# A change to a kernel

A Trainium2 kernel in raw Bass. Each change is traced through the code before it is run; then its result is given, and at the end why.

## The inputs

The reference program's inputs, by name, type and shape:

~~~text
x: float32 [64, 32, 512]
itok_Bx16_0_63: int32 [64, 16]
itok_B_207_1644: int32 [64]
itok_B_0_7: int32 [64]
itok_B_0_23: int32 [64]
itok_B_4_50: int32 [64]
L0_cond_Wq: float32 [4096, 512]
L0_cond_Wk: float32 [1024, 512]
L0_cond_Wv: float32 [1024, 512]
L0_cond_Wo: float32 [512, 4096]
L0_cond_q_norm_w: float32 [128]
L0_cond_k_norm_w: float32 [128]
L0_cond_k_cache: float32 [64, 32, 8, 128]
L0_cond_v_cache: float32 [64, 32, 8, 128]
L1_cond_W: float32 [512, 512]
L1_cond_Wr: float32 [8, 512]
L1_cond_A: float32 [8, 16, 512]
L1_cond_B: float32 [8, 512, 16]
L2_cond_W: float32 [512, 512]
L2_cond_b: float32 [512]
L2_cond_lora_As: float32 [32, 512, 16]
L2_cond_lora_Bs: float32 [32, 16, 512]
L3_cond_A: float32 [64, 512, 16]
L3_cond_B: float32 [64, 16, 512]
~~~

## The kernel

This version passes the check below. Parts that the changes do not touch are left out, as marked.

~~~python
from contextlib import ExitStack
import numpy as np
import concourse.bass as bass
from concourse import mybir
from concourse.alu_op_type import AluOpType as ALU
ACT = mybir.ActivationFunctionType
AX = mybir.AxisListType
F32 = mybir.dt.float32
F32R = mybir.dt.float32r
I32 = mybir.dt.int32
U32 = mybir.dt.uint32
P = 128
B, S, D = 64, 32, 512
DC = D // P
TOK = B * S
TB = P // S
NT = TOK // P
HQ, HK, HD = 32, 8, 128
REP = HQ // HK
NPP, PSIZE, PAGES = 16, 32, 64
L = NPP * PSIZE
KEYS = L + S
KC = L // P
ROWS = REP * S
QUARTER = 4
SLICE = 512
NQ, NK, NV = HQ * HD // SLICE, HK * HD // SLICE, HK * HD // SLICE
NSL = NQ + NK + NV
HS = SLICE // HD
# ... lines 30 to 32 left out
HI_EARLY = 20
SPLIT_FROM = 6
HALF = HD // 2
# ... lines 36 to 43 left out
ER = E * R1
LOWS = TB * R2
CH = 8
# ... lines 47 to 51 left out
def at_least(engine, sem, value):
    if not (isinstance(value, int) and value <= 0):
        engine.wait_ge(sem, value)
# ... lines 55 to 58 left out
def decoder(nc, x_t, x_rows, w_qkv, wo_t, q_norm_w, k_norm_w, inv_freq, k_pages, v_rows, block_table, seqlens,
            lang, slot2, slot3, w1_t, wr_a_t, b1_rows, w2_t, bias2, a2_rows, b2_rows, b3_rows, a3_rows, out):
    with ExitStack() as whole:
        def sem(name):
            return whole.enter_context(nc.semaphore(name))
        ident = whole.enter_context(nc.sbuf_tensor("ident", [P, P], F32))
# ... lines 65 to 71 left out
        q_dram = nc.dram_tensor("q_spill", (B, HD, HQ * S), F32, kind="Internal").ap()
        k_dram = nc.dram_tensor("k_spill", (B, HD, HK * S), F32, kind="Internal").ap()
        v_dram = nc.dram_tensor("v_spill", (TOK, HK * HD), F32, kind="Internal").ap()
        o_dram = nc.dram_tensor("o_spill", (B, HD, HQ * S), F32, kind="Internal").ap()
        with ExitStack() as ctx:
            def sb(name, shape, dt=F32):
                return ctx.enter_context(nc.sbuf_tensor(name, shape, dt))
            q_start = nc.sbuf_base
            q_t = sb("q_t", [P, 2, HK, ROWS])
# ... lines 81 to 86 left out
            pages = sb("pages", [P, B * NPP], I32)
            page_row = sb("page_row", [P, B * KC], I32)
            in_page_i = sb("in_page_i", [P, 1], I32)
            key_index = sb("key_index", [P, L])
# ... lines 91 to 94 left out
            def load_keys(sp, b, par):
                sp.dma_start(k_t[:, par, NPP].rearrange("p g n -> p (g n)"),
                             k_dram[bass.ds(b, 1)].rearrange("b d n -> (b d) n")).then_inc(qk_in[par], 16)
                _, page = nc.values_load_multi_w_load_instructions(
                    pages[0:1, bass.ds(b * NPP, NPP)], engines=[mybir.EngineType.SP], min_val=0,
                    max_val=PAGES - 1, skip_runtime_bounds_check_because="the table names pages of the cache")
                for i in range(NPP):
                    sp.dma_start(k_t[:, par, i].rearrange("p g n -> p (g n)"),
                                 k_pages[bass.ds(page[i], 1)].rearrange("b d n -> (b d) n")).then_inc(qk_in[par], 16)
            def load_queries(sp, b, par):
                sp.dma_start(q_t[:, par].rearrange("p g n -> p (g n)"),
                             q_dram[bass.ds(b, 1)].rearrange("b d n -> (b d) n")).then_inc(qk_in[par], 16)
            def name_values(b, par):
                nc.gpsimd.tensor_add(v_row[:, par], page_row[:, bass.ds(b * KC, KC)],
                                     in_page_i[:, :].broadcast_to([P, KC])).then_inc(v_named, 1)
            def gather_values(pool, par):
                for c in range(KC):
                    pool.indirect_dma_start(
                        out=v_c[:, par, c], out_offset=None, in_=v_rows[:, :],
                        in_offset=bass.IndirectOffsetOnAxis(ap=v_row[:, par, c:c + 1], axis=0)).then_inc(v_in[par], 16)
            raw = nc.alloc_sbuf_tensor_at("raw", [P, 2, TB * CH * S], F32, offset=q_start)
            place = [k_start]
            def after(name, shape, halves=""):
                at, n = place[0], int(np.prod(shape[1:])) * 4
# ... lines 119 to 125 left out
            bias = after("bias", [P, D])
# ... lines 127 to 137 left out
            def load_chunk(sp, t, c):
                src = o_dram[bass.ds(t * TB, TB), :, c * CH * S:(c + 1) * CH * S]
                sp.dma_start(raw[:, c % 2].rearrange("p (b n) -> p b n", b=TB), src.rearrange("b d n -> d b n"))\
                    .then_inc(raw_in[c], 16)
            def load_x(sp, t):
                sp.dma_start(x1[:, :], x_rows[bass.ds(t * P, P), :]).then_inc(x_rows_in, 16)
# ... lines 144 to 149 left out
            def load_weights(sp):
                sp.dma_start(w1[:, :, :], w1_t).then_inc(w_small_in, 16)
                sp.dma_start(w2[:, :, :], w2_t).then_inc(w_small_in, 16)
                sp.dma_start(bias[:, :], bias2.partition_broadcast(P)).then_inc(w_small_in, 16)
            stored = [sem("stored0"), sem("stored1")]
            loads = (load_keys, load_queries, name_values, gather_values)
            project(nc, sem, ident, *tables, q_t, k_t, v_c, v_named, wo_early, wo_start, stored, loads, x_t, w_qkv, q_norm_w, k_norm_w,
                    inv_freq, block_table, seqlens, q_dram, k_dram, v_dram)
            attend(nc, sem, ident, *tables, q_t, k_t, v_c, qk_in, v_in, v_named, wo_early, wo_in, lo_early, hi_early,
                   hi_early_done, early_split, stored, o_stored, loads, load_chunk, load_first, wo_t, v_dram, o_dram)
        buffers = (raw, wo_late, lo_late, w1, w1_lo, w2, w2_lo, wr_a, b1, bias, x1, up, down2, low_t)
        finish(nc, sem, ident, wo_early, wo_in, lo_early, hi_early, early_split, o_stored, buffers, q_start, early_bytes,
               raw_in, x_rows_in, w_small_in, load_chunk, load_x, load_late, load_weights, lang, slot2, slot3, a2_rows, b2_rows, b3_rows, a3_rows, out)
# ... lines 163 to 170 stand in the diff
        def part(buffer, start, shape, dt=F32):
            names = " ".join(f"d{i}" for i in range(len(shape) - 1))
            sizes = {f"d{i}": n for i, n in enumerate(shape[1:])}
            n = int(np.prod(shape[1:]))
            ap = buffer[:, start:start + n]
            ap = ap if dt == F32 else ap.bitcast(dt)
            return ap.rearrange(f"p ({names}) -> p {names}", **sizes)
        TRIG = NT * HALF
# ... lines 179 to 181 left out
        X_RAW = 2 * DC * QUARTER * P
        x_raw = part(k_halves[0], 0, [P, 2, DC, QUARTER * P])
        freq = part(k_halves[0], X_RAW, [P, HALF])
        seq_i = part(k_halves[0], X_RAW + HALF, [P, B], I32)
        pos = part(k_halves[0], X_RAW + HALF + B, [P, NT])
        in_page = part(k_halves[0], X_RAW + HALF + B + NT, [P, 1])
        smalls = X_RAW + HALF + B + NT + 1
        eps = part(k_halves[0], smalls, [P, 1])
        sumsq, rms, rstd = (part(k_halves[0], smalls + 1 + i * 2 * HS, [P, 2, HS]) for i in range(3))
        w_raw = part(k_halves[1], 0, [P, 2, DC, SLICE])
        part_s = part(k_halves[1], 2 * DC * SLICE, [P, HS, HD])
        norm_q = part(k_halves[0], smalls + 1 + 6 * HS, [P, HD])
        norm_k = part(k_halves[0], smalls + 1 + 6 * HS + HD, [P, HD])
        tabs = [part(v_flat, i * NT * HD, [P, NT, HD]) for i in range(4)]
        straight, crossed = {"q": tabs[0], "k": tabs[1]}, {"q": tabs[2], "k": tabs[3]}
        part_c = part(q_t[:, 0].rearrange("p g n -> p (g n)"), 0, [P, 2, HS, HD])
        roped = part(q_t[:, 1].rearrange("p g n -> p (g n)"), 0, [P, 2, HS, HD])
        x_hi = nc.alloc_sbuf_tensor_at("x_hi", [P, DC, TOK], F32R, offset=wo_start)
        stage = part(wo_flat, DC * TOK, [P, 2, QUARTER * SLICE])
        x_lo = sb("x_lo", [P, DC, TOK], F32R)
        w_hi = sb("w_hi", [P, 2, DC, SLICE], F32R)
        w_lo = sb("w_lo", [P, 2, DC, SLICE], F32R)
# ... lines 204 to 225 stand in the diff
        ident_done = sem("ident_done")
        table_step = sem("table_step")
        angles_done = sem("angles_done")
        trig_done = sem("trig_done")
        minus_done = sem("minus_done")
        straight_q_done, crossed_q_done = sem("straight_q_done"), sem("crossed_q_done")
        tables_k = sem("tables_k")
        x_hi_done = sem("x_hi_done")
        x_split = sem("x_split")
        w_hi_done = sem("w_hi_done")
        w_split = sem("w_split")
        mm_done = sem("mm_done")
        squared = sem("squared")
        summed = sem("summed")
        rooted = sem("rooted")
        rstd_done = sem("rstd_done")
        drained = sem("drained")
        straight_done = sem("straight_done")
        crossed_done = sem("crossed_done")
        roped_done = sem("roped_done")
# ... lines 246 to 310 stand in the diff
                pool.wait_ge(ident_done, 1)
                nc.gpsimd.affine_select(out=ident[:, :], in_=ident[:, :], compare_op=ALU.not_equal, fill=1.0,
                                        base=0, pattern=[[-1, P]], channel_multiplier=1).then_inc(ident_done, 1)
                pool.wait_ge(ident_done, 2)
                for i in range(TB):
                    nc.gpsimd.iota(in_page_i[PSIZE * i:PSIZE * (i + 1), :], [[0, 1]], base=0, channel_multiplier=1)\
                        .then_inc(iota_done, 1)
# ... lines 318 to 328 stand in the diff
                        .then_inc(w_split, 1)
                def table(to, trig, w, done):
                    nc.gpsimd.tensor_mul(to, trig[:, :, :], w.unsqueeze(1).broadcast_to([P, NT, HALF])).then_inc(done, 1)
                def key_table(k):
                    if k == 1:
                        pool.wait_ge(straight_q_done, 2)
                    if k % 2:
                        pool.wait_ge(tables_k, k)
                    to, trig, w = ((straight["k"][:, :, 0:HALF], cos, norm_k[:, 0:HALF]),
                                   (cos, cos, norm_k[:, HALF:HD]),
# ... lines 339 to 378 stand in the diff
                pool.wait_ge(v_named, 2)
                for par in range(2):
                    gather_values(pool, par)
            @block.scalar
# ... lines 383 to 442 stand in the diff
                def link(ins):
# ... lines 444 to 451 stand in the diff
                for i in range(TB):
                    q = slice(PSIZE * i, PSIZE * (i + 1))
                    last = nc.vector.tensor_scalar(pos[q, :], seq_f[q, i::TB], in_page[q, 0:1], None, ALU.add)
# ... lines 455 to 479 stand in the diff
                                                    op0=ALU.add, op1=ALU.add))
                nc.vector.tensor_scalar(angle, angle, PI_IN, -PI_IN, ALU.min, ALU.max).then_inc(angles_done, 1)
# ... lines 482 to 567 stand in the diff
    UNITS = 2 * HK
    PAIRS = B // 2
    BANK = 512
    CUT = 9
    CHUNKS = KC + 1
    LOW = 2
    OWN_AT = P - S
    with ExitStack() as ctx:
        def sb(name, shape, dt=F32):
            return ctx.enter_context(nc.sbuf_tensor(name, shape, dt))
        def ps(name, shape):
            return ctx.enter_context(nc.psum_tensor(name, shape, F32))
        v_own = sb("v_own", [P, 2, HK * HD])
# ... lines 581 to 588 left out
        s_run = s_bank[:, BANK - CUT * PSIZE:BANK - CUT * PSIZE + KEYS]
# ... lines 590 to 592 left out
        def chunk(c):
            return slice(c * P, (c + 1) * P) if c < KC else slice(KEYS - P, KEYS)
# ... lines 595 to 604 left out
        normed = sem("weights_normed")
# ... lines 606 to 608 left out
        summed = sem("values_summed")
# ... lines 610 to 612 left out
        def over_pairs(engine, emit, tail):
            for p in range(PAIRS):
                emit(p, p == 0)
            tail(PAIRS)
        with nc.Block() as block:
            @block.sync
            def _(sp):
                def load_v_own(b, par):
                    at_least(sp, summed, (b - 1) * HK)
                    sp.dma_start(v_own[OWN_AT:P, par], v_dram[bass.ds(b * S, S), :]).then_inc(v_own_in[par], 16)
                def store(b, par):
                    sp.wait_ge(o_out, b * HK + HK)
                    sp.dma_start(o_dram[bass.ds(b, 1)].rearrange("b d n -> (b d) n"),
                                 o_t[:, par].rearrange("p g n -> p (g n)")).then_inc(o_stored[par], 16)
                def emit(p):
# ... lines 628 to 656 left out
            def _(pool):
# ... lines 658 to 664 left out
                def emit(p):
                    for par in range(2):
                        b = p * 2 + par
                        pool.wait_ge(summed, (b - 1) * HK)
                        name_values(b, par)
                        pool.wait_ge(own_padded, 2)
                        pool.wait_ge(v_named, b + 1)
                        gather_values(pool, par)
                        if SPLIT_FROM <= b < SPLIT_FROM + HI_EARLY:
                            split_weights(b - SPLIT_FROM)
# ... lines 675 to 689 left out
                def emit(p, first):
                    for j in range(UNITS):
                        n = p * UNITS + j
                        if not (first and j < 2):
                            pt_evacuate(n - 2, j % 2)
                        if not (first and j < 4):
                            o_evacuate(n - 4, p if j >= 4 else p - 1, (j - 4) % UNITS)
                        act.wait_ge(masked, n + 1)
                        nc.scalar.activation(probs[:, j % 4], probs[:, j % 4], ACT.Exp, scale=-1.0,
                                             bias=neg_max[:, j % 2:j % 2 + 1],
                                             accum_out=row_sum[:, j % 2:j % 2 + 1]).then_inc(weighed, 1)
# ... lines 701 to 714 left out
                def invert(n, i):
                    dve.wait_ge(weighed, n + 1)
                    nc.vector.reciprocal(inv_sum[:, i:i + 1], row_sum[:, i:i + 1]).then_inc(inverted, 1)
# ... lines 718 to 777 left out
                def turn(n, j):
                    i = j % 2
                    at_least(pe, pt_a_out, n - 1)
                    at_least(pe, pt_b_out, n - 1)
                    pe.wait_ge(normed, n + 1)
                    for c in range(CHUNKS):
                        bank, at = (pt_a, c) if c < LOW else (pt_b, c - LOW)
                        last = pe.transpose(bank[i][:, at * ROWS:(at + 1) * ROWS], probs[:, j % 4, chunk(c)], ident[:, :])
                    last.then_inc(turned, 1)
                def emit(p, first):
                    for j in range(UNITS):
                        n = p * UNITS + j
                        score(n, p, j)
                        if not (first and j < 3):
                            weigh_values(n - 3, p if j >= 3 else p - 1, (j - 3) % UNITS)
                        if not (first and j < 1):
                            turn(n - 1, (j - 1) % UNITS)
# ... lines 795 to 802 left out
def finish(nc, sem, ident, wo_early, wo_in, lo_early, hi_early, early_split, o_stored, buffers, early_start, early_bytes,
# ... lines 804 to 806 left out
    with ExitStack() as ctx:
        def sb(name, shape, dt=F32):
            return ctx.enter_context(nc.sbuf_tensor(name, shape, dt))
        def ps(name, shape):
            return ctx.enter_context(nc.psum_tensor(name, shape, F32))
        raw, wo_late, lo_late, w1, w1_lo, w2, w2_lo, wr_a, b1, bias, x1, up, down2, low_t = buffers
# ... lines 813 to 821 left out
        x_t = nc.alloc_sbuf_tensor_at("x_t", [P, DC, P], F32, offset=ends[1])
# ... lines 823 to 847 left out
        turn = ps("turn", [P, D])
# ... lines 849 to 867 left out
        PIECES = range(FIRST_PIECE, HQ // WO_PIECE)
# ... lines 869 to 901 left out
                def store(t):
                    sp.wait_ge(x4_done, t + 1)
                    sp.dma_start(out[bass.ds(t * P, P), :], x[:, :]).then_inc(out_stored, 16)
# ... lines 905 to 961 left out
                def upper(t, c):
                    k = t * NCH + c
                    act.wait_ge(raw_in[c], 16 * t + 16)
                    at_least(act, chunk_done, k - 1)
                    nc.scalar.activation(o_hi[:, c % 2].rearrange("p h (b s) -> p b h s", s=S),
                                         raw[:, c % 2].rearrange("p (b h s) -> p b h s", b=TB, s=S), ACT.Copy)\
                        .then_inc(o_hi_done, 1)
# ... lines 969 to 1016 left out
                def lower(t, c):
                    k = t * NCH + c
                    dve.wait_ge(o_hi_done, k + 1)
                    nc.vector.tensor_tensor(o_lo[:, c % 2].rearrange("p h (b s) -> p b h s", s=S),
                                            raw[:, c % 2].rearrange("p (b h s) -> p b h s", b=TB, s=S),
                                            o_hi[:, c % 2].bitcast(F32).rearrange("p h (b s) -> p b h s", s=S),
                                            ALU.subtract).then_inc(o_split, 1)
# ... lines 1024 to 1230 left out
~~~

## The check

Each version is built for the chip and then run in the instruction-level simulator with its race detector on. The run must end, and the outputs must be finite and agree with the reference within bounds. A version can fail by a data race, a semaphore race, a deadlock, NaN or inf, wrong values, a read of memory that it has not written, or a refusal by the build. The simulator fills memory that was never written with NaN and refuses most reads of bytes that still belong to an earlier tile.

## Change 1, to the kernel above

~~~diff
--- before.py
+++ after.py
@@ -163,8 +163,12 @@
 def project(nc, sem, ident, seq_f, pages, page_row, in_page_i, key_index, q_t, k_t, v_c, v_named, wo_early, wo_start, stored, loads,
             x_t, w_qkv, q_norm_w, k_norm_w, inv_freq, block_table, seqlens, q_dram, k_dram, v_dram):
     MM_BANKS = 4
-    PAIRS = NSL // 2
-    PS = 2 * NT
+    ORDER = [NQ + NK, *range(NQ + NK), *range(NQ + NK + 1, NSL)]
+    KIND = ["q" if i < NQ else "k" if i < NQ + NK else "v" for i in ORDER]
+    TILES = NSL * NT
+    GROUPS = NT // QUARTER
+    QKS = (NQ + NK) * NT
+    assert KIND[0] == KIND[-1] == "v" and "v" not in KIND[1:-1]
     with ExitStack() as ctx:
         def sb(name, shape, dt=F32):
             return ctx.enter_context(nc.sbuf_tensor(name, shape, dt))
@@ -204,22 +208,25 @@
         minus_norm = sb("minus_norm", [P, 2, HALF])
         squares = sb("squares", [P, 2, HS, HD])
         normed = sb("normed", [P, 2, HS, HD])
-        stage_flat = stage.rearrange("p i n -> p (i n)")
-        angle, turns, reduced = (part(stage_flat, i * TRIG, [P, NT, HALF]) for i in range(3))
-        key_i = part(stage_flat, 3 * TRIG, [P, L], I32)
+        angle, turns = (buf[:, :, :, :].rearrange("p i h d -> p (i h d)").rearrange("p (t n) -> p t n", n=HALF)
+                        for buf in (squares, normed))
+        reduced = part(q_t[:, 0].rearrange("p g n -> p (g n)"), 0, [P, NT, HALF])
+        key_i = part(q_t[:, 1].rearrange("p g n -> p (g n)"), 0, [P, L], I32)
         cos, sin = straight["k"][:, :, HALF:HD], crossed["k"][:, :, HALF:HD]
         acc = [ctx.enter_context(nc.psum_tensor(f"acc{i}", [P, SLICE], F32)) for i in range(MM_BANKS)]
         flip = [ctx.enter_context(nc.psum_tensor(f"flip{i}", [P, SLICE], F32)) for i in range(2)]
         load_keys, load_queries, name_values, gather_values = loads
         PIECES = [(0, 1), (1, 2)] + [(t, t + 2) for t in range(2, NT, 2)]
         X_DONE = [sum(hi <= QUARTER * (q + 1) for _, hi in PIECES) for q in range(NT // QUARTER)]
-        LATE = {2: 4, 4: 5, 5: 6, 7: 7, 8: 8}
-        KEY_TABLES = [NT + 2, NT + 5, NT + 8, NT + 11]
+        LATE = {1: 4, 3: 5, 5: 6, 7: 7, 9: 8}
+        SINES_AT = (8, 10)
         def piece(k):
             lo, hi = PIECES[k]
             q = lo // QUARTER
             return slice(lo * P, hi * P), q, slice((lo - q * QUARTER) * P, (hi - q * QUARTER) * P)
         angles_in, consts_in = sem("angles_in"), sem("consts_in")
+        x_first = sem("x_first")
+        w_first = [sem(f"w_first{c}") for c in range(DC)]
         x_in = [sem("x_in0"), sem("x_in1")]
         w_in = [sem("w_in0"), sem("w_in1")]
         iota_done = sem("iota_done")
@@ -246,65 +253,73 @@
         flipped = sem("flipped")
         staged_qk = sem("staged_qk")
         staged_v = sem("staged_v")
-        KIND = ["q"] * (NQ // 2) + ["k"] * (NK // 2) + ["v"] * (NV // 2)
-        QKS = (NQ + NK) * NT
-        def over_pairs(engine, emit):
-            emit(0, "q", None)
-            with engine.Fori(1, NQ // 2) as p:
-                emit(p, "q", "q")
-            for p in range(NQ // 2, PAIRS):
-                emit(p, KIND[p], KIND[p - 1])
+        def kind(n):
+            return KIND[n // NT] if 0 <= n < TILES else None
+        def is_qk(n):
+            return kind(n) in ("q", "k")
+        def qk_before(n):
+            return min(max(n - NT, 0), QKS)
+        def v_before(n):
+            return min(n, NT) + max(n - NT - QKS, 0)
+        def group_of(n):
+            return n // QUARTER
+        def w_landed(engine, s):
+            engine.wait_ge(w_in[s % 2], 16 * (s // 2 + s % 2))
+        def acc_of(n):
+            return acc[n % MM_BANKS]
         with nc.Block() as block:
             @block.sync
             def _(sp):
+                half = QUARTER * P // 2
+                sp.dma_start(x_raw[:, 0, :, 0:half], x_t[0][:, :, 0:half]).then_inc(x_first, 16)
+                for c in range(DC):
+                    sp.dma_start(w_raw[:, 0, c], w_qkv[ORDER[0]][:, c]).then_inc(w_first[c], 16)
+                sp.dma_start(x_raw[:, 0, :, half:2 * half], x_t[0][:, :, half:2 * half]).then_inc(x_in[0], 16)
+                sp.dma_start(x_raw[:, 1], x_t[1]).then_inc(x_in[1], 16)
                 sp.dma_start(seq_i, seqlens.partition_broadcast(P)).then_inc(angles_in, 16)
                 sp.dma_start(freq, inv_freq.partition_broadcast(P)).then_inc(angles_in, 16)
-                sp.dma_start(w_raw[:, 0], w_qkv[0]).then_inc(w_in[0], 16)
-                sp.dma_start(x_raw[:, 0], x_t[0]).then_inc(x_in[0], 16)
+                sp.dma_start(w_raw[:, 1], w_qkv[ORDER[1]]).then_inc(w_in[1], 16)
                 sp.dma_start(norm_q, q_norm_w.partition_broadcast(P)).then_inc(consts_in, 16)
                 sp.dma_start(norm_k, k_norm_w.partition_broadcast(P)).then_inc(consts_in, 16)
                 sp.dma_start(pages[:, :], block_table.partition_broadcast(P)).then_inc(consts_in, 16)
-                sp.dma_start(x_raw[:, 1], x_t[1]).then_inc(x_in[1], 16)
-                sp.dma_start(w_raw[:, 1], w_qkv[1]).then_inc(w_in[1], 16)
                 for q in range(2, NT // QUARTER):
                     sp.wait_ge(x_split, X_DONE[q - 2])
                     sp.dma_start(x_raw[:, q % 2], x_t[q]).then_inc(x_in[q % 2], 16)
                 def first_batch(par):
                     if par == 0:
                         for i in range(2):
-                            sp.wait_ge(stored[i], 16 * (NQ + NK) * (NT // QUARTER) // 2)
+                            sp.wait_ge(stored[i], 16 * (NSL - 1) * GROUPS // 2)
                         sp.wait_ge(x_split, len(PIECES))
                         sp.wait_ge(flipped, QKS)
                         sp.wait_ge(tables_k, 4)
-                    else:
                         sp.wait_ge(w_split, DC * NSL)
                     load_keys(sp, par, par)
                     load_queries(sp, par, par)
-                def emit(p, kind, before):
-                    for par in range(2):
-                        s = p * 2 + par
-                        if kind != "v":
-                            sp.wait_ge(w_split, DC * s + DC)
-                            sp.dma_start(w_raw[:, par], w_qkv[bass.ds(s + 2, 1)].rearrange("a p c n -> (a p) c n")
-                                         if not isinstance(s, int) else w_qkv[s + 2]).then_inc(w_in[par], 16)
-                        for g in range(NT // QUARTER):
-                            buf = stage[:, g % 2]
-                            if kind == "v":
-                                sp.wait_ge(staged_v, NT * s - QKS + QUARTER * (g + 1))
-                                n = s - NQ - NK
-                                dst = v_dram[g * QUARTER * P:(g + 1) * QUARTER * P, n * SLICE:(n + 1) * SLICE]
-                                sp.dma_start(dst.rearrange("(t p) n -> p t n", p=P),
-                                             buf.rearrange("p (t n) -> p t n", n=SLICE)).then_inc(stored[g % 2], 16)
-                            else:
-                                sp.wait_ge(staged_qk, NT * s + QUARTER * (g + 1))
-                                to, n = (q_dram, s) if kind == "q" else (k_dram, s - NQ)
-                                b0 = g * QUARTER * TB
-                                dst = to[b0:b0 + QUARTER * TB, :, bass.ds(n * HS * S, HS * S)]
-                                sp.dma_start(dst.rearrange("b d n -> d b n"),
-                                             buf.rearrange("p (b n) -> p b n", n=HS * S)).then_inc(stored[g % 2], 16)
-                            if kind == "v" and g == 1:
-                                first_batch(par)
-                over_pairs(sp, emit)
+                def follow_weights(s):
+                    if s + 2 < NSL:
+                        sp.wait_ge(w_split, DC * s + DC)
+                        sp.dma_start(w_raw[:, s % 2], w_qkv[ORDER[s + 2]]).then_inc(w_in[s % 2], 16)
+                def store(s, g):
+                    buf, i = stage[:, g % 2], ORDER[s]
+                    last = (s * GROUPS + g + 1) * QUARTER
+                    if KIND[s] == "v":
+                        sp.wait_ge(staged_v, v_before(last))
+                        at = (i - NQ - NK) * SLICE
+                        dst = v_dram[g * QUARTER * P:(g + 1) * QUARTER * P, at:at + SLICE]
+                        sp.dma_start(dst.rearrange("(t p) n -> p t n", p=P),
+                                     buf.rearrange("p (t n) -> p t n", n=SLICE)).then_inc(stored[g % 2], 16)
+                    else:
+                        sp.wait_ge(staged_qk, qk_before(last))
+                        to, at = (q_dram, i * HS * S) if KIND[s] == "q" else (k_dram, (i - NQ) * HS * S)
+                        dst = to[g * QUARTER * TB:(g + 1) * QUARTER * TB, :, at:at + HS * S]
+                        sp.dma_start(dst.rearrange("b d n -> d b n"),
+                                     buf.rearrange("p (b n) -> p b n", n=HS * S)).then_inc(stored[g % 2], 16)
+                for s in range(NSL):
+                    follow_weights(s)
+                    for g in range(GROUPS):
+                        store(s, g)
+                        if s == NSL - 1 and g < 2:
+                            first_batch(g)
             @block.gpsimd
             def _(pool):
                 nc.gpsimd.memset(ident[:, :], 0.0).then_inc(ident_done, 1)
@@ -318,11 +333,15 @@
                 pool.wait_ge(iota_done, TB)
                 nc.gpsimd.iota(key_i[:, :], [[1, L]], base=0, channel_multiplier=0).then_inc(iota_done, 1)
                 pool.wait_ge(iota_done, TB + 1)
-                nc.gpsimd.tensor_copy(key_index[:, :], key_i)
+                nc.gpsimd.tensor_copy(key_index[:, :], key_i).then_inc(iota_done, 1)
                 for c in (1, 3):
                     pool.wait_ge(w_hi_done, c + 1)
                     nc.gpsimd.tensor_sub(w_lo[:, 0, c], w_raw[:, 0, c], w_hi[:, 0, c].bitcast(F32)).then_inc(w_split, 1)
-                def split(s, par, c):
+                def split(s, c):
+                    par = s % 2
+                    if c == 0:
+                        w_landed(pool, s)
+                        at_least(pool, mm_done, NT * (s - 1))
                     nc.gpsimd.tensor_copy(w_hi[:, par, c], w_raw[:, par, c]).then_inc(w_hi_done, 1)
                     pool.wait_ge(w_hi_done, DC * s + c + 1)
                     nc.gpsimd.tensor_sub(w_lo[:, par, c], w_raw[:, par, c], w_hi[:, par, c].bitcast(F32))\
@@ -339,40 +358,34 @@
                                    (crossed["k"][:, :, 0:HALF], sin, minus_norm[:, 1]),
                                    (sin, sin, norm_k[:, 0:HALF]))[k]
                     table(to, trig, w, tables_k)
+                for c in range(DC):
+                    split(1, c)
                 pool.wait_ge(minus_done, 2)
-                pool.wait_ge(trig_done, 1)
                 pool.wait_ge(consts_in, 16 * 3)
+                pool.wait_ge(trig_done, 2)
                 table(crossed["q"][:, :, 0:HALF], sin, minus_norm[:, 0], crossed_q_done)
                 table(crossed["q"][:, :, HALF:HD], sin, norm_q[:, 0:HALF], crossed_q_done)
                 pool.wait_ge(crossed_q_done, 2)
-                pool.wait_ge(trig_done, 2)
-                def emit(p, kind, before):
-                    if kind == "k":
+                for k in range(4):
+                    key_table(k)
+                def cross(n):
+                    m, i, t = qk_before(n), n % 2, n % NT
+                    if m == (NQ * NT):
                         pool.wait_ge(tables_k, 4)
-                    for j in range(PS):
-                        n = p * PS + j
-                        par, t = j // NT, j % NT
-                        s = p * 2 + par + 1
-                        splits = t in (3, 6, 9, 12) and not (kind == "v" and par == 1)
-                        if splits and t == 3:
-                            pool.wait_ge(w_in[1 - par], 16 * p + 16 if par == 0 else 16 * p + 32)
-                            at_least(pool, mm_done, NT * (s - 1))
-                        lag = kind if j >= 2 else before
-                        if lag in ("q", "k"):
-                            m, i = n - 2, j % 2
-                            pool.wait_ge(drained, m + 1)
-                            at_least(pool, roped_done, m - 1)
-                            cr = crossed[lag]
-                            for lo, hi in ((0, HALF), (HALF, 0)):
-                                last = nc.gpsimd.tensor_mul(
-                                    part_c[:, i, :, lo:lo + HALF], normed[:, i, :, hi:hi + HALF],
-                                    cr[:, (j - 2) % NT, lo:lo + HALF].unsqueeze(1).broadcast_to([P, HS, HALF]))
-                            last.then_inc(crossed_done, 1)
-                        if splits:
-                            split(s, 1 - par, t // 3 - 1)
-                        if before is None and j in KEY_TABLES:
-                            key_table(KEY_TABLES.index(j))
-                over_pairs(pool, emit)
+                    pool.wait_ge(drained, m + 1)
+                    at_least(pool, roped_done, m - 1)
+                    cr = crossed[kind(n)]
+                    for lo, hi in ((0, HALF), (HALF, 0)):
+                        last = nc.gpsimd.tensor_mul(
+                            part_c[:, i, :, lo:lo + HALF], normed[:, i, :, hi:hi + HALF],
+                            cr[:, t, lo:lo + HALF].unsqueeze(1).broadcast_to([P, HS, HALF]))
+                    last.then_inc(crossed_done, 1)
+                for n in range(NT, TILES + 2):
+                    s, t = n // NT + 1, n % NT
+                    if is_qk(n - 2):
+                        cross(n - 2)
+                    if t in (3, 6, 9, 12) and s < NSL:
+                        split(s, t // 3 - 1)
                 pool.wait_ge(roped_done, QKS)
                 for par in range(2):
                     name_values(par, par)
@@ -383,60 +396,65 @@
             def _(act):
                 def upper(k):
                     cols, q, raw = piece(k)
-                    act.wait_ge(x_in[q % 2], 16 * (q // 2 + 1))
+                    if k < 2:
+                        act.wait_ge(x_first, 16)
+                    else:
+                        act.wait_ge(x_in[q % 2], 16 * (q // 2 + 1))
                     nc.scalar.activation(x_hi[:, :, cols], x_raw[:, q % 2, :, raw], ACT.Copy).then_inc(x_hi_done, 1)
-                act.wait_ge(w_in[0], 16)
+                def sine(i):
+                    act.wait_ge(angles_done, i + 1)
+                    nc.scalar.activation((sin, cos)[i], (reduced, angle)[i], ACT.Sin).then_inc(trig_done, 1)
+                def wait_stage(n):
+                    if n % QUARTER == 0:
+                        g = group_of(n)
+                        at_least(act, stored[g % 2], 16 * (g // 2))
+                def stage_of(n):
+                    t = n % QUARTER
+                    return stage[:, group_of(n) % 2, t * SLICE:(t + 1) * SLICE]
+                def stage_turned(n):
+                    act.wait_ge(flipped, qk_before(n) + 1)
+                    wait_stage(n)
+                    nc.scalar.activation(stage_of(n).rearrange("p (b h s) -> p b h s", h=HS, s=S),
+                                         flip[n % 2][:, :].rearrange("p (h b s) -> p b h s", h=HS, s=S), ACT.Copy)\
+                        .then_inc(staged_qk, 1)
+                def stage_values(n):
+                    act.wait_ge(mm_done, n + 1)
+                    wait_stage(n)
+                    nc.scalar.activation(stage_of(n), acc_of(n)[:, :], ACT.Copy).then_inc(staged_v, 1)
+                def drain(n):
+                    m, i = qk_before(n), n % 2
+                    act.wait_ge(summed, m + 1)
+                    nc.scalar.activation(rms[:, i], sumsq[:, i], ACT.Sqrt, bias=eps[:, 0:1], scale=1.0 / HD)\
+                        .then_inc(rooted, 1)
+                    act.wait_ge(rstd_done, m + 1)
+                    at_least(act, roped_done, m - 1)
+                    for h in range(HS):
+                        last = nc.scalar.activation(normed[:, i, h], acc_of(n)[:, h * HD:(h + 1) * HD], ACT.Copy,
+                                                    scale=rstd[:, i, h:h + 1])
+                    last.then_inc(drained, 1)
+                def square(n):
+                    act.wait_ge(mm_done, n + 1)
+                    nc.scalar.activation(squares[:, n % 2], acc_of(n)[:, :].rearrange("p (h d) -> p h d", d=HD),
+                                         ACT.Square).then_inc(squared, 1)
+                upper(0)
                 for c in range(DC):
+                    act.wait_ge(w_first[c], 16)
                     nc.scalar.activation(w_hi[:, 0, c], w_raw[:, 0, c], ACT.Copy).then_inc(w_hi_done, 1)
-                for k in range(4):
+                for k in range(1, 4):
                     upper(k)
-                act.wait_ge(angles_done, 1)
-                nc.scalar.activation(sin, reduced, ACT.Sin).then_inc(trig_done, 1)
-                act.wait_ge(angles_done, 2)
-                nc.scalar.activation(cos, angle, ACT.Sin).then_inc(trig_done, 1)
-                def emit(p, kind, before):
-                    for j in range(PS):
-                        n = p * PS + j
-                        lag = kind if j >= 4 else before
-                        if lag in ("q", "k"):
-                            m, t = n - 4, (j - 4) % NT
-                            act.wait_ge(flipped, m + 1)
-                            g, s2 = t // QUARTER, (p * 2 + (j - 4) // NT) * 2
-                            if t % QUARTER == 0:
-                                at_least(act, stored[g % 2], 16 * (s2 + g // 2))
-                            to = stage[:, g % 2, (t % QUARTER) * SLICE:(t % QUARTER + 1) * SLICE]
-                            nc.scalar.activation(to.rearrange("p (b h s) -> p b h s", h=HS, s=S),
-                                                 flip[j % 2][:, :].rearrange("p (h b s) -> p b h s", h=HS, s=S),
-                                                 ACT.Copy).then_inc(staged_qk, 1)
-                        lag, i = (kind if j >= 1 else before), (j - 1) % 2
-                        if lag in ("q", "k"):
-                            act.wait_ge(summed, n)
-                            nc.scalar.activation(rms[:, i], sumsq[:, i], ACT.Sqrt, bias=eps[:, 0:1], scale=1.0 / HD)\
-                                .then_inc(rooted, 1)
-                        if lag in ("q", "k"):
-                            act.wait_ge(rstd_done, n)
-                            at_least(act, roped_done, n - 2)
-                            for h in range(HS):
-                                last = nc.scalar.activation(normed[:, i, h],
-                                                            acc[(j - 1) % MM_BANKS][:, h * HD:(h + 1) * HD],
-                                                            ACT.Copy, scale=rstd[:, i, h:h + 1])
-                            last.then_inc(drained, 1)
-                        if kind != "v":
-                            act.wait_ge(mm_done, n + 1)
-                            nc.scalar.activation(squares[:, j % 2], acc[j % MM_BANKS][:, :].rearrange(
-                                "p (h d) -> p h d", d=HD), ACT.Square).then_inc(squared, 1)
-                        if kind == "v":
-                            act.wait_ge(mm_done, n + 1)
-                            t = j % NT
-                            if t % QUARTER == 0:
-                                g = t // QUARTER
-                                s = p * 2 + j // NT
-                                act.wait_ge(stored[g % 2], 16 * (s * 2 + g // 2))
-                            nc.scalar.activation(stage[:, (t // QUARTER) % 2, (t % QUARTER) * SLICE:(t % QUARTER + 1) * SLICE],
-                                                 acc[j % MM_BANKS][:, :], ACT.Copy).then_inc(staged_v, 1)
-                        if before is None and j + 1 in LATE:
-                            upper(LATE[j + 1])
-                over_pairs(act, emit)
+                for n in range(TILES + 4):
+                    if is_qk(n - 4):
+                        stage_turned(n - 4)
+                    if is_qk(n - 1):
+                        drain(n - 1)
+                    if is_qk(n):
+                        square(n)
+                    elif kind(n) == "v":
+                        stage_values(n)
+                    if n in LATE:
+                        upper(LATE[n])
+                    if n in SINES_AT:
+                        sine(SINES_AT.index(n))
             @block.vector
             def _(dve):
                 steps = [0]
@@ -444,8 +462,20 @@
                     steps[0] += 1
                     ins.then_inc(table_step, 1)
                     dve.wait_ge(table_step, steps[0])
+                def lower(k):
+                    cols, q, raw = piece(k)
+                    dve.wait_ge(x_hi_done, k + 1)
+                    nc.vector.tensor_tensor(x_lo[:, :, cols], x_raw[:, q % 2, :, raw], x_hi[:, :, cols].bitcast(F32),
+                                            ALU.subtract).then_inc(x_split, 1)
                 nc.vector.memset(eps[:, :], RMS_EPS)
-                dve.wait_ge(iota_done, TB + 1)
+                lower(0)
+                for c in (0, 2):
+                    dve.wait_ge(w_hi_done, c + 1)
+                    nc.vector.tensor_tensor(w_lo[:, 0, c], w_raw[:, 0, c], w_hi[:, 0, c].bitcast(F32), ALU.subtract)\
+                        .then_inc(w_split, 1)
+                for k in range(1, 4):
+                    lower(k)
+                dve.wait_ge(iota_done, TB + 2)
                 dve.wait_ge(angles_in, 16 * 2)
                 link(nc.vector.tensor_copy(in_page, in_page_i[:, :]))
                 link(nc.vector.tensor_copy(seq_f[:, :], seq_i))
@@ -455,25 +485,15 @@
                 link(last)
                 link(nc.vector.tensor_tensor(angle, pos.unsqueeze(2).broadcast_to([P, NT, HALF]),
                                              freq.unsqueeze(1).broadcast_to([P, NT, HALF]), ALU.mult))
-                for c in (0, 2):
-                    dve.wait_ge(w_hi_done, c + 1)
-                    nc.vector.tensor_tensor(w_lo[:, 0, c], w_raw[:, 0, c], w_hi[:, 0, c].bitcast(F32), ALU.subtract)\
-                        .then_inc(w_split, 1)
-                def lower(k):
-                    cols, q, raw = piece(k)
-                    dve.wait_ge(x_hi_done, k + 1)
-                    nc.vector.tensor_tensor(x_lo[:, :, cols], x_raw[:, q % 2, :, raw], x_hi[:, :, cols].bitcast(F32),
-                                            ALU.subtract).then_inc(x_split, 1)
-                lower(0)
                 link(nc.vector.tensor_scalar(turns, angle, 1.0 / TWO_PI, ROUND, ALU.mult, ALU.add))
+                lower(4)
                 link(nc.vector.tensor_scalar(turns, turns, ROUND, None, ALU.subtract))
                 link(nc.vector.scalar_tensor_tensor(out=reduced, in0=turns, scalar=-TWO_PI_HI, in1=angle,
                                                     op0=ALU.mult, op1=ALU.add))
                 link(nc.vector.scalar_tensor_tensor(out=reduced, in0=turns, scalar=-TWO_PI_LO, in1=reduced,
                                                     op0=ALU.mult, op1=ALU.add))
-                lower(1)
                 nc.vector.tensor_scalar(reduced, reduced, PI_IN, -PI_IN, ALU.min, ALU.max).then_inc(angles_done, 1)
-                lower(2)
+                lower(5)
                 dve.wait_ge(angles_done, 1)
                 link(nc.vector.tensor_scalar(turns, reduced, TWO_PI / 4, -TWO_PI, ALU.is_gt, ALU.mult))
                 link(nc.vector.scalar_tensor_tensor(out=angle, in0=reduced, scalar=TWO_PI / 4, in1=turns,
@@ -482,86 +502,94 @@
                 dve.wait_ge(consts_in, 16 * 3)
                 for i, norm in enumerate((norm_q, norm_k)):
                     nc.vector.tensor_scalar(minus_norm[:, i], norm[:, HALF:HD], -1.0, None, ALU.mult).then_inc(minus_done, 1)
-                lower(3)
-                def page_rows():
-                    for i in range(TB):
-                        q = slice(PSIZE * i, PSIZE * (i + 1))
-                        nc.vector.tensor_scalar(page_row[q, :].rearrange("p (b c) -> p b c", c=KC),
-                                                pages[q, :].rearrange("p (b c i) -> p b c i", c=KC, i=TB)[:, :, :, i],
-                                                float(PSIZE), None, ALU.mult)
-                def query_tables():
-                    dve.wait_ge(trig_done, 2)
-                    for half in (slice(0, HALF), slice(HALF, HD)):
-                        nc.vector.tensor_tensor(straight["q"][:, :, half], cos, norm_q[:, half].unsqueeze(1).broadcast_to([P, NT, HALF]),
-                                                ALU.mult).then_inc(straight_q_done, 1)
-                    dve.wait_ge(straight_q_done, 2)
-                def emit(p, kind, before):
-                    if kind == "k":
+                for i in range(TB):
+                    q = slice(PSIZE * i, PSIZE * (i + 1))
+                    nc.vector.tensor_scalar(page_row[q, :].rearrange("p (b c) -> p b c", c=KC),
+                                            pages[q, :].rearrange("p (b c i) -> p b c i", c=KC, i=TB)[:, :, :, i],
+                                            float(PSIZE), None, ALU.mult)
+                for k in range(6, len(PIECES)):
+                    lower(k)
+                dve.wait_ge(trig_done, 2)
+                for half in (slice(0, HALF), slice(HALF, HD)):
+                    nc.vector.tensor_tensor(straight["q"][:, :, half], cos, norm_q[:, half].unsqueeze(1).broadcast_to([P, NT, HALF]),
+                                            ALU.mult).then_inc(straight_q_done, 1)
+                dve.wait_ge(straight_q_done, 2)
+                def go_straight(n):
+                    m, i, t = qk_before(n), n % 2, n % NT
+                    if m == NQ * NT:
                         dve.wait_ge(tables_k, 4)
-                    for j in range(PS):
-                        n = p * PS + j
-                        rope = kind if j >= 2 else before
-                        m, i, t = n - 2, j % 2, (j - 2) % NT
-                        if rope in ("q", "k"):
-                            at_least(dve, roped_done, m)
-                            dve.wait_ge(drained, m + 1)
-                            nc.vector.tensor_tensor(part_s[:, :, :], normed[:, i],
-                                                    straight[rope][:, t].unsqueeze(1).broadcast_to([P, HS, HD]),
-                                                    ALU.mult).then_inc(straight_done, 1)
-                        if (kind if j >= 1 else before) in ("q", "k"):
-                            dve.wait_ge(rooted, n)
-                            nc.vector.reciprocal(rstd[:, 1 - i], rms[:, 1 - i]).then_inc(rstd_done, 1)
-                        if rope in ("q", "k"):
-                            dve.wait_ge(straight_done, m + 1)
-                            dve.wait_ge(crossed_done, m + 1)
-                            at_least(dve, flipped, m - 1)
-                            nc.vector.tensor_tensor(roped[:, i], part_s[:, :, :], part_c[:, i], ALU.add)\
-                                .then_inc(roped_done, 1)
-                        if kind != "v":
-                            dve.wait_ge(squared, n + 1)
-                            nc.vector.tensor_reduce(sumsq[:, j % 2], squares[:, j % 2], AX.X, ALU.add).then_inc(summed, 1)
-                        if before is None and j == 0:
-                            query_tables()
-                        if before is None and j == NT - 1:
-                            page_rows()
-                        if before is None and j in LATE:
-                            lower(LATE[j])
-                over_pairs(dve, emit)
+                    at_least(dve, roped_done, m)
+                    dve.wait_ge(drained, m + 1)
+                    nc.vector.tensor_tensor(part_s[:, :, :], normed[:, i],
+                                            straight[kind(n)][:, t].unsqueeze(1).broadcast_to([P, HS, HD]),
+                                            ALU.mult).then_inc(straight_done, 1)
+                def invert(n):
+                    m, i = qk_before(n), n % 2
+                    dve.wait_ge(rooted, m + 1)
+                    nc.vector.reciprocal(rstd[:, i], rms[:, i]).then_inc(rstd_done, 1)
+                def add(n):
+                    m, i = qk_before(n), n % 2
+                    dve.wait_ge(straight_done, m + 1)
+                    dve.wait_ge(crossed_done, m + 1)
+                    at_least(dve, flipped, m - 1)
+                    nc.vector.tensor_tensor(roped[:, i], part_s[:, :, :], part_c[:, i], ALU.add)\
+                        .then_inc(roped_done, 1)
+                def total(n):
+                    dve.wait_ge(squared, qk_before(n) + 1)
+                    nc.vector.tensor_reduce(sumsq[:, n % 2], squares[:, n % 2], AX.X, ALU.add).then_inc(summed, 1)
+                for n in range(NT, TILES + 2):
+                    if is_qk(n - 2):
+                        go_straight(n - 2)
+                    if is_qk(n - 1):
+                        invert(n - 1)
+                    if is_qk(n - 2):
+                        add(n - 2)
+                    if is_qk(n):
+                        total(n)
             @block.tensor
             def _(pe):
                 pe.wait_ge(ident_done, 2)
-                def emit(p, kind, before):
-                    for j in range(PS):
-                        n = p * PS + j
-                        par, t = j // NT, j % NT
-                        if t == 0:
-                            pe.wait_ge(w_split, DC * (p * 2 + par) + DC)
-                        if isinstance(p, int) and p == 0 and par == 0 and t in dict(PIECES):
-                            k = [lo for lo, _ in PIECES].index(t)
-                            pe.wait_ge(x_split, k + 1)
-                        if kind == "v":
-                            if j < MM_BANKS:
-                                pe.wait_ge(drained, n - MM_BANKS + 1)
-                            else:
-                                pe.wait_ge(staged_v, j - MM_BANKS + 1)
-                        else:
-                            at_least(pe, drained, n - MM_BANKS + 1)
-                        bank = acc[j % MM_BANKS][:, :]
-                        for c in range(DC):
-                            toks = slice(t * P, (t + 1) * P)
-                            pe.matmul(bank, x_hi[:, c, toks], w_hi[:, par, c], start=c == 0, stop=False)
-                            pe.matmul(bank, x_hi[:, c, toks], w_lo[:, par, c], start=False, stop=False)
-                            last = pe.matmul(bank, x_lo[:, c, toks], w_hi[:, par, c], start=False, stop=c == DC - 1)
-                        last.then_inc(mm_done, 1)
-                        lag = kind if j >= 3 else before
-                        if lag in ("q", "k"):
-                            m, i = n - 3, (j - 3) % 2
-                            pe.wait_ge(roped_done, m + 1)
-                            at_least(pe, staged_qk, m - 1)
-                            for h in range(HS):
-                                last = pe.transpose(flip[i][:, h * P:(h + 1) * P], roped[:, i, h], ident[:, :])
-                            last.then_inc(flipped, 1)
-                over_pairs(pe, emit)
+                def first_tile():
+                    toks, bank = slice(0, P), acc_of(0)[:, :]
+                    pe.wait_ge(x_hi_done, 1)
+                    for c in range(DC):
+                        pe.wait_ge(w_hi_done, c + 1)
+                        pe.matmul(bank, x_hi[:, c, toks], w_hi[:, 0, c], start=c == 0, stop=False)
+                    pe.wait_ge(x_split, 1)
+                    for c in range(DC):
+                        pe.matmul(bank, x_lo[:, c, toks], w_hi[:, 0, c], start=False, stop=False)
+                    pe.wait_ge(w_split, DC)
+                    for c in range(DC):
+                        last = pe.matmul(bank, x_hi[:, c, toks], w_lo[:, 0, c], start=False, stop=c == DC - 1)
+                    last.then_inc(mm_done, 1)
+                def multiply(n):
+                    s, t = n // NT, n % NT
+                    if t == 0:
+                        pe.wait_ge(w_split, DC * s + DC)
+                    if s == 0 and t in dict(PIECES):
+                        pe.wait_ge(x_split, [lo for lo, _ in PIECES].index(t) + 1)
+                    if is_qk(n - MM_BANKS):
+                        pe.wait_ge(drained, qk_before(n - MM_BANKS) + 1)
+                    elif n >= MM_BANKS:
+                        pe.wait_ge(staged_v, v_before(n - MM_BANKS) + 1)
+                    bank, toks = acc_of(n)[:, :], slice(t * P, (t + 1) * P)
+                    for c in range(DC):
+                        pe.matmul(bank, x_hi[:, c, toks], w_hi[:, s % 2, c], start=c == 0, stop=False)
+                        pe.matmul(bank, x_hi[:, c, toks], w_lo[:, s % 2, c], start=False, stop=False)
+                        last = pe.matmul(bank, x_lo[:, c, toks], w_hi[:, s % 2, c], start=False, stop=c == DC - 1)
+                    last.then_inc(mm_done, 1)
+                def turn(n):
+                    m, i = qk_before(n), n % 2
+                    pe.wait_ge(roped_done, m + 1)
+                    at_least(pe, staged_qk, m - 1)
+                    for h in range(HS):
+                        last = pe.transpose(flip[i][:, h * P:(h + 1) * P], roped[:, i, h], ident[:, :])
+                    last.then_inc(flipped, 1)
+                first_tile()
+                for n in range(1, TILES):
+                    multiply(n)
+                    if is_qk(n - 3):
+                        turn(n - 3)
 def attend(nc, sem, ident, seq_f, pages, page_row, in_page_i, key_index, q_t, k_t, v_c, qk_in, v_in, v_named, wo_early,
            wo_in, lo_early, hi_early, hi_early_done, early_split, stored, o_stored, loads, load_chunk, load_first, wo_t,
            v_dram, o_dram):
~~~

### Trace

1. The hunks in order.
 - `ORDER`, `KIND`, `TILES`, `GROUPS`, `QKS`: one value slice moves to the front of the slices.
 - `angle`, `turns` move to `squares`, `normed`; `reduced`, `key_i` move to the two halves of `q_t`; `LATE`, `SINES_AT`; new semaphores `x_first`, `w_first[c]`.
 - Sync: the first loads are split, slice 0 no longer increments `w_in[0]`, and `follow_weights`, `store`, `first_batch` are unrolled.
 - GpSimd: `key_index` copy now increments `iota_done`; `split(s, c)` carries its own waits; `split(1, c)` moves to the setup; key tables move there too.
 - Scalar: `upper`, `sine`, `stage_values`, `drain`, `square` run over a flat tile index.
 - Vector: `lower(0..3)` and the two subtractions go first, the table work after, the loop starts at tile 16.
 - Tensor: `first_tile`, then `multiply`, `turn`; banks `acc[0..3]`, `flip[0..1]`.

2. Constants. NQ = 8, NK = 2, NV = 2, so NSL = 12, NT = 16, TILES = 192, QKS = 160, GROUPS = 4. `ORDER` is [10, 0..9, 11] and KIND is v, eight q, two k, v, so the assertion holds.

3. Aliased scratch. `squares` and `normed` hold 2*4*128 = 1024 elements, as many as NT*HALF = 1024, so the reshape fits. Could `square(16)` overwrite `angle` early? Scalar reads `angle` in `sine(1)` at n = 10, after `act.wait_ge(angles_done, i + 1)` with value 2, and that follows the last Vector write. `square(16)` waits `mm_done` 17, and Tensor reaches that only after its wait for `staged_v` 13, which Scalar raises at n = 12, after `sine(1)`. `turns` is last read by a linked Vector operation before `angles_done` 2, so `drain(16)` is ordered after it as well.

4. `reduced` shares `q_t[:, 0]` with `part_c`. `part_c` is first written by `cross(16)`, after `pool.wait_ge(trig_done, 2)`; both sines are done by then. `key_i` shares `q_t[:, 1]` with `roped`. Vector waits `iota_done, TB + 2`, which includes the copy out of `key_i`, before it can reach `add(16)`. Both close.

5. x loads. PIECES has 9 entries. `half` = 256 columns covers tiles 0 and 1, which are pieces 0 and 1, both waiting on `x_first` 16. Piece 2 waits `x_in[0]` 16, pieces 3 and 4 `x_in[1]` 16, pieces 5 and 6 `x_in[0]` 32, pieces 7 and 8 `x_in[1]` 32. X_DONE[0] = 3 and X_DONE[1] = 5, so each reload follows the splits of its buffer. No two transfers of one semaphore are in flight together.

6. Could the start deadlock? `lower(4)` needs `upper(4)`, issued by Scalar at n = 1 after `mm_done` 2, which needs `x_split` 2. `lower(5)` needs `upper(5)` at n = 3, with the q = 2 load released by `x_split` 3. `sine(0)` at n = 8 needs `angles_done` 1, which needs only `lower(4)` ahead of it; `sine(1)` at n = 10 needs `lower(5)`. Tensor at n = 8, 10, 12, 14 needs `x_split` 6, 7, 8, 9, from `upper` at n = 3, 5, 7, 9. Scalar at n = 8 needs `stored[0]` 16, from `store(0, 0)`, which needs `staged_v` 4. No cycle appears.

7. Weights landing. `w_landed` asks 16*(s//2 + s%2): s = 1 gives 16 on `w_in[1]`, s = 2 gives 16 on `w_in[0]` (whose first slice now uses `w_first`), s = 3 gives 32. These agree with the issued loads.

8. Who increments `w_split`? For slice 0, GpSimd does c = 1, 3:
 `for c in (1, 3): pool.wait_ge(w_hi_done, c + 1)`, with a `.then_inc(w_split, 1)` each. Vector does `for c in (0, 2)`, one each. Together 4. Tensor consumes it with `pe.wait_ge(w_split, DC)`, and Sync with `sp.wait_ge(w_split, DC * s + DC)`, which is 4 at s = 0.

9. Can another increment fill that 4? The setup now has `for c in range(DC): split(1, c)` ahead of `pool.wait_ge(minus_done, 2)`. `split(1, 0)` waits `w_in[1]` 16, and `at_least(pool, mm_done, NT * (s - 1))` has value 0 and so emits nothing. It then waits `w_hi_done` 5 and increments `w_split`; `split(1, 1)` increments it again.

10. Does some wait put these after Vector's two? GpSimd's waits up to that point are on `ident_done`, `iota_done`, `w_hi_done` and `w_in[1]`. `w_hi_done` 1..4 come from Scalar's casts, and 5 up from GpSimd itself. `w_in[1]` comes from a Sync transfer issued with no wait ahead of it. None descends from Vector's subtractions, which stand behind `lower(0)` on another engine. So GpSimd's count can run 1, 2, 3, 4 with Vector's chunks 0 and 2 still open.

11. Was this ordered before? The removed loop ran its first split at t == 3, behind the cross product at j = 2 with `pool.wait_ge(drained, m + 1)`. That needed tile 0 drained, hence multiplied, hence `w_split` 4. Moving the split to setup dropped that link, and `mm_done` at value 0 does not replace it.

12. Consequence. `pe.wait_ge(w_split, DC)` can be met by GpSimd's c = 1, 3 and slice 1's c = 0, 1. Tensor then reads `w_lo[:, 0, 0]` and `w_lo[:, 0, 2]` unordered with Vector's writes. Sync's reload of `w_raw[:, 0]` in `follow_weights(0)` is not exposed in this way: it stands behind the waits for `x_split` 3 and 5, which Vector raises after its two subtractions. The Trainium skill says that engines run in parallel and synchronize only through semaphores, so the likely timing, with Vector earlier, establishes nothing.

13. `w_hi_done` has two incrementing engines as well: GpSimd's first increment there follows its wait for 4, so Scalar's four are complete. It closes, which leaves `w_split` as the exception.

14. Remaining places. `store`: `stored[0]` 352 in `first_batch(0)` could be mixed with `store(11, 0)`, but Scalar at n = 176 already waited `stored[0]` at 16*22 = 352 before staging that data. `stored[1]` has just 22 transfers issued there. Accumulators: tile 20 waits `drained` 1, tile 180 waits `staged_v` 17, both the right reuse of bank 0. From `split(2)` on, `mm_done` 16*(s-1) implies that slice s-1's `w_split` was reached, so later slices are ordered.

15. Forecast: the one fault is the threshold 4 of `w_split`, which slice 1's increments can satisfy in place of Vector's. The data race on `w_lo` follows from it, so the semaphore race should be named first. It is a lack of ordering in the code, independent of actual timing, so a race detector should meet it at the opening tile.

Verdict before the run: it fails with a semaphore race (chance of passing: 8 in 100).

### Result

The version failed with a semaphore race.

~~~text
SemaphoreRace: Pool (I-461) increments semaphore 141:w_split from 4 to 5 and is not ordered after PE (I-5191)'s wait for it >= 4, which can be met by DVE (I-3357) (incremented it to 1), DVE (I-3359) (incremented it to 3) and also by DVE (I-3357) (incremented it to 1) and this update: on hardware the wait may pass after either.
~~~

## Trying a fix

Steps 9 to 12 found it. Pool (I-461), raising `w_split` from 4 to 5, is the slice-1 `split` they describe; PE (I-5191) waits in `first_tile`, and DVE (I-3357, I-3359) are the two subtractions. Pool can wait for `DC` before `split(1, c)`.

~~~diff
--- before.py
+++ after.py
@@ -359,4 +359,5 @@
                                    (sin, sin, norm_k[:, 0:HALF]))[k]
                     table(to, trig, w, tables_k)
+                pool.wait_ge(w_split, DC)
                 for c in range(DC):
                     split(1, c)
~~~

Every slice-1 increment now follows all four that the waits for 4 count. Later `w_split` increments come from GpSimd alone. The new wait adds no cycle: Vector's two subtractions need only Scalar's `upper(0)` and casts, fed by unconditional loads. No count or space changes. The remaining risk is a fault elsewhere in this large change that the early stop hid; steps 3 to 7 and 14 hold on recounting. Chance of passing: 86 in 100.

The patched version passed the check.

The run confirms that the wait for `DC` removes the `w_split` race and adds no deadlock; the patched version was not run on a chip. The patch cures the fault. It orders slightly more than the fault needs: `split(1, 0)`'s `tensor_copy`, which increments only `w_hi_done`, is held too. The forecast says that step 14 holds. "`mm_done` 16*(s-1) implies that slice s-1's `w_split` was reached" is false: it covers slices 0 to s-2.

## Why change 1 failed

An increment that a wait for at least a count did not count is safe when it is ordered after the wait or after the increments that the wait counted. The message states the first half; the second is how the patch closes it. Before the change, `drained` for tile 0 gave the first. A chip could be harmed: engines synchronize only through semaphores (the Trainium skill's architecture page), so the tensor engine may read `w_lo[:, 0, 0]` or `w_lo[:, 0, 2]` unwritten; not run.

The trace in hindsight. The forecast of the trace was right. Steps 9 to 11 decided it. Recounted: 2 + 2 increments for slice 0, four more for slice 1, threshold 4; `w_landed` 16, 16, 32 for s = 1, 2, 3; `stored` 352. The conclusion of step 14 on later slices holds for another reason than the one it gives: `split(s, 0)` comes at t == 3, after `cross` of slice s-1's second tile has waited on `drained`, so the tensor engine's wait for that slice has passed. The result bears out step 12, that likely timing does not protect the wait: the message shows Vector's increments already made and still objects. The pass of the patched version agrees with the steps that closed the other buffers and semaphores, in the simulator only.

To carry over. When work for a later round is moved ahead of a wait that tied it to the earlier round, check whether its increments can fill a threshold that another engine's increments on the same semaphore were meant to reach.
